# A change to a kernel

A Trainium2 kernel in raw Bass. Each change is traced through the code before it is run; then its result is given, and at the end why.

## The inputs

From the reference program:

~~~python
kernel_name = 'mk_conv_seq_d2_conv_nchw64_d6ac4a'
~~~

The reference program's inputs, by name, type and shape:

~~~text
x: float32 [8, 64, 256, 256]
L0_conv_gauss_kernel: float32 [9, 9]
L0_conv_w1: float32 [64, 32]
L0_conv_b1: float32 [32]
L0_conv_w2: float32 [32, 1]
L0_conv_b2: float32 [1]
L1_conv_Ws: float32 [9, 64]
L1_conv_bs: float32 [9]
L1_conv_W1: float32 [12, 64]
L1_conv_b1: float32 [12]
L1_conv_W2: float32 [576, 12]
L1_conv_b2: float32 [576]
L1_conv_std_ch: float32 [576]
L1_conv_Wc: float32 [64, 64, 3, 3]
L1_conv_bc: float32 [64]
~~~

## The kernel

This version passes the check below. Parts that the changes do not touch are left out, as marked.

~~~python
from contextlib import ExitStack
import numpy as np
import concourse.bass as bass
from concourse import mybir
ALU = mybir.AluOpType
ACT = mybir.ActivationFunctionType
F32 = mybir.dt.float32
BF16 = mybir.dt.bfloat16
AX_X = mybir.AxisListType.X
B, C, H, W = 8, 64, 256, 256
HID, MID = 32, 12
K0, R0 = 9, 4
ROWS = H // 2
BAND = 8
NBAND = ROWS // BAND
COLS = 64
NQ = W // COLS
NT = COLS // 16
# ... lines 19 to 24 stand in the diff
BLK = 2 * NT + 1
TAPS = 9
NC1 = ROWS // 2 + 1
NO1 = ROWS // 2
NPIX = H * W
STD_SPATIAL = 1.4142135623730951 / 3
EPS1 = 1e-10
NPOOL = 5
NDVE = TAPS - NPOOL
FAR = -1.0e30
# ... lines 35 to 40 stand in the diff
        def sb(name, shape, dt=F32):
            return ctx.enter_context(nc.sbuf_tensor(name, shape, dt))
        def sem(name):
            return ctx.enter_context(nc.semaphore(name))
        E = sb("image", [128, ER, EW])
        g_neg = sb("g_neg", [128, 2, 64])
        g81_neg = sb("g81_neg", [128, K0 * K0])
        sel_a_sb = sb("sel_a_sb", [AROWS, NV], BF16)
        ident_sb = sb("ident_sb", [128, 128])
        ident16_sb = sb("ident16_sb", [128, 128], BF16)
        w1_sb = sb("w1_sb", [128, 2 * HID])
        w2_sb = sb("w2_sb", [2 * HID, 2])
        ws_sb = sb("ws_sb", [128, FR])
        stats = sb("stats", [128, NBAND * NQ, 6])
        cols = sb("cols", [128, 64])
# ... lines 56 to 59 left out
        sums = cols[:, 16:24]
        pooled_c, h12_c = cols[:, 24:25], cols[0:MID, 25:26]
        cf = cols[:, 26:35]
        cm_c, css_c, csd_c, cr_c = (cols[:, i:i + 1] for i in range(35, 39))
# ... lines 64 to 70 stand in the diff
        xr = xreg[:, :].rearrange("p (r w) -> p r w", w=XW)
        at = 0
        xt_f, at = carve(work, at, 2 * BLK * 128)
        xt = xt_f.rearrange("p (n j s c) -> p n j s c", n=2, j=BLK, s=2)
        xb_f, at = carve(work, at, 3 * 384)
# ... lines 76 to 93 stand in the diff
        center_sb = work[0:FR, 1536:1536 + FR]
        bs_raw = work[0:FR, 1700:1701]
        at = 0
        y1_f, at = carve(xreg, at, 8 * EW)
        y1 = y1_f.rearrange("p (r w) -> p r w", w=EW)
        p_f, at = carve(xreg, at, NPOOL * 512)
        prod = p_f.rearrange("p (n f) -> p n f", n=NPOOL)
        suma, at = carve(xreg, at, 512)
        sumb, at = carve(xreg, at, 512)
        tmp_f, at = carve(xreg, at, 1024)
        tmp = tmp_f.rearrange("p (n f) -> p n f", n=2)
        sf_f, at = carve(xreg, at, TAPS * 64)
        sel_sf_sb = sf_f[0:AROWS, :].bitcast(BF16).rearrange("p (t m) -> p t m", t=TAPS)
        stage_f, at = carve(xreg, at, 1024)
        stage = stage_f.rearrange("p (n f) -> p n f", n=2)
        at = 0
        wconv_f, at = carve(work, at, TAPS * 128)
        wconv_sb = wconv_f.rearrange("p (t m) -> p t m", t=TAPS)
        mlp2_f, at = carve(work, at, TAPS * 128)
        mlp2_sb = mlp2_f[0:MID, :].rearrange("p (t m) -> p t m", t=TAPS)
        pair_f, at = carve(work, at, 256)
        pair_sb = pair_f.rearrange("p (k m) -> p k m", k=2)
        mlp1_sb, at = carve(work, at, MID)
        mb2_sb, at = carve(work, at, TAPS)
        std_sb, at = carve(work, at, TAPS + 1)
        ss_f, at = carve(work, at, 2 * 256)
        sf_st = ss_f[0:AROWS, :].bitcast(BF16).rearrange("p (n f) -> p n f", n=2)
        fs_f, at = carve(work, at, 512)
        fs = fs_f[0:FR, :]
        lifted, at = carve(work, at, 512)
        fx_f, at = carve(work, at, 2 * 72)
        fx = fx_f.rearrange("p (n v t) -> p n v t", n=2, t=TAPS)
        fq_f, at = carve(work, at, 3 * 72)
        fq, fn, fres = (fq_f[:, 72 * j:72 * j + 72] for j in range(3))
        fsum, at = carve(work, at, 8)
        fsd_f, at = carve(work, at, 16)
        fsd = fsd_f.rearrange("p (n v) -> p n v", n=2)
        frec, at = carve(work, at, 8)
        fp_f, at = carve(work, at, 192)
        f_parts = fp_f.bitcast(BF16).rearrange("p (j g v) -> p j g v", j=4, g=3)
# ... lines 134 to 141 stand in the diff
        fst_ps = banks[2][:, 128:384].bitcast(BF16)[0:AROWS]
        const_in = sem("const_in")
        setup_dve = sem("setup_dve")
        setup_pool = sem("setup_pool")
        center_ready = sem("center_ready")
        x_in = [sem(f"x_in{i}") for i in range(XSLOTS)]
        ring_free = sem("ring_free")
        pads_done = sem("pads_done")
        pad16_done = sem("pad16_done")
# ... lines 151 to 157 stand in the diff
        abc_ready, arg_done, exp_done, bands_done = (
            sem(n) for n in ("abc_ready", "arg_done", "exp_done", "bands_done"))
        rs_ready, rs_done, blur_done, e_done = (
            sem(n) for n in ("rs_ready", "rs_done", "blur_done", "e_done"))
        xb_done, xt_ready, xt_done = sem("xb_done"), sem("xt_ready"), sem("xt_done")
        stats_done, mv_done, pair_ready, nd = (
            sem(n) for n in ("stats_done", "mv_done", "pair_ready", "norm_steps"))
        nvar_done, nsd_done, ncoef_done = sem("nvar_done"), sem("nsd_done"), sem("ncoef_done")
        norm_act, norm_dve, sums_dve = sem("norm_act"), sem("norm_dve"), sem("sums_dve")
        pooled_done, mlp1_ready, h12_done, mlp2_ready = (
            sem(n) for n in ("pooled_done", "mlp1_ready", "h12_done", "mlp2_ready"))
        cf_steps, css_done, csd_done = sem("cf_steps"), sem("css_done"), sem("csd_done")
        fpad_done = sem("fpad_done")
        halo_in, l1_const = sem("halo_in"), sem("l1_const")
        f_ready, fs_done, fx_ready, fx_done, fq_done, fsum_done, fsd_done = (
            sem(n) for n in ("f_ready", "fs_done", "fx_ready", "fx_done", "fq_done", "fsum_done", "fsd_done"))
        feps_done, frec_done, fnorm_done, f_hi, f_res, f_mid, f_parts_done, f_turned, f_split = (
            sem(n) for n in ("feps_done", "frec_done", "fnorm_done", "f_hi", "f_res", "f_mid",
                             "f_parts_done", "f_turned", "f_split"))
        spread_ready, prod_done, suma_done, sumb_done = (
            sem(n) for n in ("spread_ready", "prod_done", "suma_done", "sumb_done"))
        y1_ready, y1_edge, conv_ready, out_done = (
            sem(n) for n in ("y1_ready", "y1_edge", "conv_ready", "out_done"))
        lifted_done = sem("lifted_done")
        stored = [sem("stored0"), sem("stored1")]
        N_CONST = 13
        block = ctx.enter_context(nc.Block())
        def x_loaded(b, i, kk):
            slot = kk % XSLOTS
            per_image = 32 * (5 if slot == 0 else 4)
            return x_in[slot], b * per_image + i * 32 + 32 * (kk // XSLOTS + 1)
        def pieces8(nn):
            first = BAND * nn + R0
# ... lines 191 to 196 stand in the diff
            for which, value in values:
                eng.wait_ge(which, value)
        @block.sync
        def _(sp):
            for dst, src in ((graw_sb, graw), (gin_sb, gin), (gout_sb, gout), (g81_neg[:, :], g81),
# ... lines 202 to 205 left out
                sp.dma_start(dst, src).then_inc(const_in, 16)
            def load_group(b, i, kk):
                static = isinstance(i, int)
                k = XSLOTS * i + kk
                slot = kk % XSLOTS
                img = x[bass.ds(b, 1)].rearrange("a c r w -> (a c) r w")
                for s in range(2):
                    lo, n, at = s * ROWS + BAND * k - R0, BAND, BAND * slot
                    if static and k == 0 and s == 0:
                        lo, n, at = 0, BAND - R0, at + R0
                    if static and k == NBAND and s == 1:
                        n = BAND - R0
                    src = img[:, lo:lo + n, :] if static else img[:, bass.ds(lo, n), :]
                    sp.dma_start(xr[C * s:C * s + C, at:at + n, R0:R0 + W], src).then_inc(x_in[slot], 16)
            with sp.Fori(0, B) as b:
# ... lines 221 to 223 left out
                def refill(i, kk):
                    hold(sp, (e_done, b * (NBAND * NQ) + i * (4 * NQ) + (kk - 4 + 1) * NQ))
# ... lines 226 to 230 left out
                hold(sp, (e_done, (b + 1) * (NBAND * NQ)))
                for dst, src in ((pair_sb, pair), (wconv_sb, wconv), (mlp1_sb, mlp1), (mlp2_sb, mlp2), (mb2_sb, mb2),
                                 (std_sb[:, 0:TAPS], stdch), (sel_sf_sb.bitcast(mybir.dt.uint16), sel_sf)):
                    sp.dma_start(dst, src).then_inc(l1_const, 16)
                hold(sp, (norm_act, 5 * b + 5), (norm_dve, 3 * b + 3))
                sp.dma_start(E[0:C, ROWS + 2:ROWS + 4, 1:1 + W], E[C:2 * C, 2:4, 1:1 + W]).then_inc(halo_in, 16)
                sp.dma_start(E[C:2 * C, 0:2, 1:1 + W], E[0:C, ROWS:ROWS + 2, 1:1 + W]).then_inc(halo_in, 16)
                with sp.Fori(0, NO1 // 2) as i:
                    for j in range(2):
                        hold(sp, (out_done, b * NO1 + 2 * i + (1 + j)))
                        dst = out[bass.ds(b, 1)].rearrange("a c r w -> (a c) r w")
                        for s in range(2):
                            src = stage[C * s:C * s + C, j, :].rearrange("p (r w) -> p r w", w=W)
                            sp.dma_start(dst[:, bass.ds(i * 4 + (s * ROWS + 2 * j), 2), :], src)\
# ... lines 245 to 247 left out
        def _(pe):
# ... lines 249 to 252 left out
            def hidden(b, i, nn, q):
                if not (isinstance(i, int) and 16 * i + 4 * nn + q == 0):
                    pe.wait_ge(h_done, b * 64 + i * 16 + (nn * 4 + q))
                dst = h_ps[0:2 * HID, :].rearrange("p (g r c) -> p g r c", g=8, r=BAND)
                parts = pieces8(nn % XSLOTS)
                for ring, row, n in parts:
                    src = xr[:, ring:ring + n, R0 + COLS * q:R0 + COLS * q + COLS]
                    mm = pe.matmul(dst[:, :, row:row + n, :], w1_sb[:, :],
                                   src.rearrange("p r (g c) -> p g r c", c=8), start=True, stop=True)
                mm.then_inc(h_ready, 1)
            def width(b, i, nn, q):
# ... lines 264 to 269 stand in the diff
                                   start=True, stop=True)
                if q == NQ - 1:
# ... lines 272 to 279 stand in the diff
                first = isinstance(i, int) and 4 * i + nn == 0 and q == 0 and g == 0
                if not first:
                    pe.wait_ge(xt_done, b * 192 + i * 48 + (nn * 12 + q * 3 + g))
                pe.wait_ge(xb_done, b * 192 + i * 48 + (nn * 12 + q * 3 + g + 1))
                for j in range(3):
                    mm = pe.transpose(xt_ps[:, 128 * j:128 * j + 128], xb[:, g, j, :], ident_sb[:, :])
                mm.then_inc(xt_ready, 1)
            def spread_a(b, i, nn, u, fresh=False):
# ... lines 288 to 290 left out
                if u == 0 or fresh:
                    pe.wait_ge(stack_done[0], b * NBAND + i * 4 + (nn + 1))
                for t in range(NT):
                    v = 2 * (NT * q + t) + s
                    mm = pe.matmul(abc_ps[u % 2][:, 128 * t:128 * t + 128],
                                   sel_a_sb[:, v:v + 1].to_broadcast([AROWS, 128]), a_st[:, nn % 2, 0, :],
                                   start=True, stop=True)
                mm.then_inc(abc_ready, 1)
            def spread_r(b, i, nn, q, first):
                if not first:
                    pe.wait_ge(rs_done, b * 64 + i * 16 + (nn * 4 + q))
                if q == 0:
                    pe.wait_ge(stack_done[1], b * NBAND + i * 4 + (nn + 1))
                for t in range(NT):
                    for s in range(2):
                        v = 2 * (NT * q + t) + s
                        mm = pe.matmul(rs_ps[C * s:C * s + C, 128 * t:128 * t + 128],
# ... lines 308 to 328 stand in the diff
                    pe.wait_ge(*x_loaded(b, i, nn + 2))
# ... lines 330 to 345 stand in the diff
                        if u == 1:
                            width(b, i, nn + 1, 1)
# ... lines 348 to 356 stand in the diff
                            hidden(b, i, nn + 1, 1)
# ... lines 358 to 368 stand in the diff
                rows = E[:, bass.ds(i * 8 + (2 * kk + 1), 2), 1:1 + W] if not isinstance(i, int) else \
                    E[:, 8 * i + 2 * kk + 1:8 * i + 2 * kk + 3, 1:1 + W]
                pe.matmul(f_ps[0:FR, :], ws_sb[:, :], rows, start=True, stop=True).then_inc(f_ready, 1)
            def turn_filters(b, i, kk):
# ... lines 373 to 376 left out
                for j in range(4):
                    mm = pe.transpose(fx_ps[:, FR * j:FR * j + FR], fs[:, 128 * j:128 * j + 128],
                                      ident_sb[0:FR, 0:FR])
                mm.then_inc(fx_ready, 1)
            def turn_split(b, i, kk):
# ... lines 382 to 386 left out
                for j in range(4):
                    mm = pe.transpose(fst_ps[:, 128 * j:128 * j + 128],
                                      f_parts[:, j].rearrange("p g v -> p (g v)"), ident16_sb[:, :])
                mm.then_inc(f_turned, 1)
# ... lines 391 to 397 left out
            def conv_tap(b, i, kk, t):
# ... lines 399 to 411 left out
                for row, n in ([(0, 2)] if r < 7 else [(0, 1), (1, 1)]):
                    ring = (r + row) % 8
                    mm = pe.matmul(cp[:, W * row:W * row + W * n], wconv_sb[:, t, :],
                                   y1[:, ring:ring + n, dx:dx + W],
                                   start=(t == 0), stop=(t == TAPS - 1), skip_group_check=True)
                if t == TAPS - 1:
                    mm.then_inc(conv_ready, 1)
# ... lines 419 to 430 left out
            with pe.Fori(0, B) as b:
# ... lines 432 to 435 left out
                for q in range(NQ):
                    hidden(b, 0, 0, q)
                    width(b, 0, 0, q)
                for g in range(3):
                    turn_blocks(b, 0, 0, 0, g)
                turn_parts(b, 0, 0, 0)
# ... lines 442 to 450 left out
                spread_r(b, 3, 3, NQ - 1, False)
# ... lines 452 to 465 left out
                for t in range(TAPS):
                    mm = pe.matmul(small_ps[:, 16 + t:17 + t], mlp2_sb[:, t, :], h12_c, start=True, stop=True)
                mm.then_inc(mlp2_ready, 1)
# ... lines 469 to 482 left out
        def _(act):
            act.wait_ge(const_in, 16 * N_CONST)
            def relu(b, i, nn, q):
                act.wait_ge(h_ready, b * 64 + i * 16 + (nn * 4 + q + 1))
                act.activation(h_sb, h_ps[0:2 * HID, :], ACT.Relu,
                               bias=b1_c[0:2 * HID]).then_inc(h_done, 1)
# ... lines 489 to 502 stand in the diff
                    act.wait_ge(blur_done, b * 64 + i * 16 + (nn * 4 + q))
                act.activation(rs_sb, rs_ps[:, :], ACT.Copy).then_inc(rs_done, 1)
            def keep_block(b, i, nn, q, g):
                act.wait_ge(xt_ready, b * 192 + i * 48 + (nn * 12 + q * 3 + g + 1))
                act.activation(xt[:, q % 2, 3 * g:3 * g + 3, :, 0:C],
                               xt_ps[:, 0:384].rearrange("p (j s c) -> p j s c", j=3, s=2),
# ... lines 509 to 545 stand in the diff
                    act.wait_ge(fx_ready, b * NC1 + i * 4 + kk)
                act.activation(fs, f_ps[0:FR, :], ACT.Identity, bias=bs_c[0:FR],
                               scale=STD_SPATIAL).then_inc(fs_done, 1)
            def filt_square(b, i, kk):
# ... lines 550 to 554 left out
            def filt_sqrt(b, i, kk):
                act.wait_ge(fsum_done, b * NC1 + i * 4 + (kk + 1))
                act.activation(fsd[:, kk % 2], fsum, ACT.Sqrt,
                               scale=1.0 / ((TAPS - 1) * STD_SPATIAL ** 2)).then_inc(fsd_done, 1)
# ... lines 559 to 570 left out
            def lift(b, i, kk):
# ... lines 572 to 574 left out
                act.activation(lifted, sumb, ACT.Relu, scale=-0.9).then_inc(lifted_done, 1)
# ... lines 576 to 584 left out
                if k + 1 < NC1:
                    filt_keep(b, i, kk + 1)
                lift(b, i, kk)
            with act.Fori(0, B) as b:
# ... lines 589 to 595 stand in the diff
                    weights(b, 0, 0, u)
                for nn in range(4):
                    band_steps(b, 0, nn, False)
                with act.Fori(1, 3) as i:
                    for nn in range(4):
                        band_steps(b, i, nn, False)
                for nn in range(4):
                    band_steps(b, 3, nn, nn == 3)
                keep_r(b, 3, 3, NQ - 1, False)
# ... lines 605 to 607 left out
                for j in range(5):
                    rows = E[:, 2 + 16 * j:18 + 16 * j, 1:1 + W]
                    act.activation(rows, rows, ACT.Identity, bias=nmr_c, scale=rstd_c,
                                   accum_out=sums[:, j:j + 1]).then_inc(norm_act, 1)
                act.wait_ge(mlp1_ready, b + 1)
                act.activation(h12_c, small_ps[0:MID, 8:9], ACT.Relu, bias=mb1_c[0:MID],
                               scale=1.0 / NPIX).then_inc(h12_done, 1)
# ... lines 615 to 619 left out
                act.activation(csd_c, css_c, ACT.Sqrt, scale=1.0 / (TAPS - 1)).then_inc(csd_done, 1)
# ... lines 621 to 632 left out
        def _(dve):
            dve.wait_ge(const_in, 16 * N_CONST)
            gflat = g_neg[:, :, :].rearrange("p k o -> p (k o)")
            dve.tensor_tensor(gflat, graw_sb, gin_sb, ALU.mult).then_inc(setup_dve, 1)
            dve.tensor_scalar(g81_neg[:, :], g81_neg[:, :], -1.0, None, ALU.mult).then_inc(setup_dve, 1)
            wv = ws_sb[:, :].rearrange("p (s t) -> p s t", t=TAPS)
            dve.tensor_reduce(wmean, wv, AX_X, ALU.add).then_inc(nd, 1)
            dve.wait_ge(setup_dve, 2)
            dve.scalar_tensor_tensor(gflat, gflat, -1.0, gout_sb, ALU.mult, ALU.add).then_inc(setup_dve, 1)
            dve.wait_ge(nd, 1)
            dve.tensor_scalar(wmean, wmean, -1.0 / TAPS, None, ALU.mult).then_inc(nd, 1)
            dve.wait_ge(nd, 2)
            dve.tensor_tensor(wv, wv, wmean.unsqueeze(2).to_broadcast([128, 2, TAPS]), ALU.add)\
               .then_inc(setup_dve, 1)
            dve.wait_ge(center_ready, 1)
            dve.tensor_scalar(bs_c[0:FR], small_ps[0:FR, 0:1], STD_SPATIAL, None, ALU.mult)\
# ... lines 649 to 651 left out
            def width_a(b, i, nn):
                dve.wait_ge(ks_ready, b * NBAND + i * 4 + (nn + 1))
                dve.tensor_scalar(ka, k_ps, b2_c, 0.0, ALU.add, ALU.max).then_inc(k1_done, 1)
                dve.wait_ge(k1_done, b * NBAND + i * 4 + (nn + 1))
                dve.tensor_scalar(kb, ka, 20.0, 1.0, ALU.mult, ALU.add).then_inc(k2_done, 1)
            def split(b, i, nn, k, src):
                n = b * NBAND + i * 4 + (nn + 1)
                if not (isinstance(i, int) and 4 * i + nn == 0):
                    dve.wait_ge(parts_turned[k], b * NBAND + i * 4 + nn)
                dve.tensor_copy(a_parts[:, k, 0], src).then_inc(hi_done[k], 1)
                dve.wait_ge(hi_done[k], n)
                dve.tensor_tensor(res_pix, src, a_parts[:, k, 0], ALU.subtract).then_inc(res_done[k], 1)
# ... lines 664 to 666 left out
                dve.tensor_tensor(a_parts[:, k, 2], res_pix, a_parts[:, k, 1], ALU.subtract)\
                   .then_inc(parts_done[k], 1)
            def width_b(b, i, nn):
                dve.wait_ge(ksq_done, b * NBAND + i * 4 + (nn + 1))
# ... lines 671 to 678 stand in the diff
            def keep_parts(b, i, nn, k):
                dve.wait_ge(parts_turned[k], b * NBAND + i * 4 + (nn + 1))
# ... lines 681 to 707 stand in the diff
                rows = slice(4 * BAND * i + r0, 4 * BAND * i + r0 + BAND) if isinstance(i, int) else \
                    bass.ds(i * (4 * BAND) + r0, BAND)
                at = slice(16 * i + 4 * nn + q, 16 * i + 4 * nn + q + 1) if isinstance(i, int) else \
                    bass.ds(i * 16 + (4 * nn + q), 1)
                dve.bn_stats(stats[:, at, :].rearrange("p a s -> p (a s)"), E[:, rows, 1 + c0:1 + c0 + COLS])\
                   .then_inc(stats_done, 1)
# ... lines 714 to 738 stand in the diff
                    dve.wait_ge(fsd_done, b * NC1 + i * 4 + kk)
                dve.tensor_reduce(fsum, fq.rearrange("p (v t) -> p v t", t=TAPS), AX_X, ALU.add)\
                   .then_inc(fsum_done, 1)
            def reciprocal(b, i, kk):
                n = b * NC1 + i * 4 + (kk + 1)
                dve.wait_ge(fsd_done, n)
                dve.tensor_scalar(fsd[:, kk % 2], fsd[:, kk % 2], EPS1, None, ALU.add).then_inc(feps_done, 1)
# ... lines 746 to 749 left out
            def tap(b, i, kk, t):
# ... lines 751 to 756 left out
                dst = prod[:, t, :] if t < NPOOL else sumb if t == NPOOL else tmp[:, t % 2, :]
                dy, dx = t // 3, t % 3
                r0 = 2 * kk + dy
                rows = slice(8 * i + r0, 8 * i + r0 + 2) if isinstance(i, int) else bass.ds(i * 8 + r0, 2)
                dve.scalar_tensor_tensor(dst.rearrange("p (r w) -> p r w", w=W),
                                         spread_ps[t % 3][:, :].rearrange("p (r w) -> p r w", w=W),
                                         cf[:, t:t + 1], E[:, rows, dx:dx + W], ALU.mult, ALU.mult)\
                   .then_inc(prod_done, 1)
            def add(b, i, kk, n, src, t):
# ... lines 766 to 768 left out
                dve.tensor_tensor(sumb, sumb, src, ALU.add).then_inc(sumb_done, 1)
            def final(b, i, kk):
# ... lines 771 to 774 left out
                rows = slice(8 * i + r0, 8 * i + r0 + 2) if isinstance(i, int) else bass.ds(i * 8 + r0, 2)
                dve.scalar_tensor_tensor(stage[:, (kk - 1) % 2, :].rearrange("p (r w) -> p r w", w=W),
                                         conv_ps[kk % 2][:, :].rearrange("p (r w) -> p r w", w=W),
                                         bconv_c, E[:, rows, 1:1 + W], ALU.add, ALU.add)\
                   .then_inc(out_done, 1)
            def l1_step(b, i, kk):
                k = 4 * i + kk if isinstance(i, int) else None
                for t in range(TAPS):
# ... lines 783 to 789 left out
                    if t > NPOOL + 1:
                        add(b, i, kk, t - NPOOL - 2, tmp[:, (t - 1) % 2, :], t - 1)
                add(b, i, kk, NDVE - 2, tmp[:, (TAPS - 1) % 2, :], TAPS - 1)
                dve.wait_ge(suma_done, b * ((NPOOL - 1) * NC1) + i * (4 * (NPOOL - 1)) + (NPOOL - 1) * (kk + 1))
                add(b, i, kk, NDVE - 1, suma, TAPS - 1)
# ... lines 795 to 803 stand in the diff
                    for nn in range(4):
                        band_steps(b, i, nn, False)
                for nn in range(4):
                    band_steps(b, 3, nn, nn == 3)
                enhance(b, 3, 3, NQ - 1)
# ... lines 809 to 814 left out
                dve.tensor_tensor(var_c, pv[:, 2:3], pv[:, 2:3], ALU.mult).then_inc(nd, 1)
                dve.wait_ge(nd, n0 + 2)
                dve.tensor_tensor(var_c, var_c, pv[:, 1:2], ALU.add).then_inc(nd, 1)
                dve.wait_ge(nd, n0 + 3)
                dve.tensor_scalar(var_c, var_c, 1e-5, None, ALU.add).then_inc(nvar_done, 1)
# ... lines 820 to 822 left out
                dve.tensor_scalar(nmr_c, pv[:, 0:1], -1.0, rstd_c, ALU.mult, ALU.mult).then_inc(ncoef_done, 1)
                dve.wait_ge(ncoef_done, b + 1)
                for j in range(5, 8):
                    rows = E[:, 2 + 16 * j:18 + 16 * j, 1:1 + W]
                    dve.tensor_scalar(rows, rows, rstd_c, nmr_c, ALU.mult, ALU.add).then_inc(norm_dve, 1)
                for j in range(5, 8):
                    dve.wait_ge(norm_dve, 3 * b + (j - 4))
                    dve.tensor_reduce(sums[:, j:j + 1], E[:, 2 + 16 * j:18 + 16 * j, 1:1 + W],
                                      mybir.AxisListType.XY, ALU.add).then_inc(sums_dve, 1)
                dve.wait_ge(norm_act, 5 * b + 5)
                dve.wait_ge(sums_dve, 3 * b + 3)
                dve.tensor_reduce(pooled_c, sums, AX_X, ALU.add).then_inc(pooled_done, 1)
                square_sum(b, 0, 0)
                c0 = b * 7
                dve.wait_ge(mlp2_ready, b + 1)
                dve.tensor_tensor(cc, small_ps[:, 16:16 + TAPS], mb2_sb, ALU.add).then_inc(cf_steps, 1)
                dve.wait_ge(cf_steps, c0 + 1)
                dve.tensor_reduce(cm_c, cc, AX_X, ALU.add).then_inc(cf_steps, 1)
                dve.wait_ge(cf_steps, c0 + 2)
                dve.tensor_scalar(cm_c, cm_c, -1.0 / TAPS, None, ALU.mult).then_inc(cf_steps, 1)
                dve.wait_ge(cf_steps, c0 + 3)
                dve.tensor_scalar(cc, cc, cm_c, None, ALU.add).then_inc(cf_steps, 1)
                dve.wait_ge(cf_steps, c0 + 4)
                dve.tensor_tensor(cf, cc, cc, ALU.mult).then_inc(cf_steps, 1)
                dve.wait_ge(cf_steps, c0 + 5)
                dve.tensor_reduce(css_c, cf, AX_X, ALU.add).then_inc(css_done, 1)
                dve.wait_ge(csd_done, b + 1)
                dve.tensor_scalar(csd_c, csd_c, EPS1, None, ALU.add).then_inc(cf_steps, 1)
                dve.wait_ge(cf_steps, c0 + 6)
                dve.reciprocal(cr_c, csd_c).then_inc(cf_steps, 1)
                dve.wait_ge(cf_steps, c0 + 7)
                dve.scalar_tensor_tensor(cf, cc, cr_c, std_sb[:, 0:TAPS], ALU.mult, ALU.mult)\
# ... lines 855 to 868 left out
        def _(pool):
            pool.wait_ge(setup_dve, 4)
            pool.wait_ge(center_ready, 1)
            pool.memset(E[:, 0:2, :], 0.0).then_inc(setup_pool, 1)
            pool.memset(E[:, ER - 2:ER, :], 0.0).then_inc(setup_pool, 1)
            pool.memset(E[:, 2:ER - 2, 0:1], 0.0).then_inc(setup_pool, 1)
            pool.memset(E[:, 2:ER - 2, EW - 1:EW], 0.0).then_inc(setup_pool, 1)
            def pack(b, i, nn, q):
                for g in range(3):
                    first = isinstance(i, int) and 4 * i + nn == 0 and q == 0
                    if not first:
                        hold(pool, (xt_ready, b * 192 + i * 48 + (nn * 12 + q * 3 + g - 2)))
                    c0 = COLS * q + 24 * g
                    dst = xb[:, g].rearrange("p j (r c) -> p j r c", c=8)
                    lo = BAND * (nn % XSLOTS)
                    parts = [(lo, 0, 16)] if nn % XSLOTS < XSLOTS - 1 else [(lo, 0, 8), (0, 8, 8)]
                    for ring, row, n in parts:
                        src = xr[:, ring:ring + n, c0:c0 + 24].rearrange("p r (j c) -> p j r c", c=8)
                        op = pool.tensor_copy(dst[:, :, row:row + n, :], src)
                    op.then_inc(xb_done, 1)
            def band_steps(b, i, nn, last):
                for q in range(NQ):
                    nq, nb = (q + 1, nn) if q + 1 < NQ else (0, nn + 1)
                    if nq == 0 and not last:
                        pool.wait_ge(*x_loaded(b, i, nb + 1))
# ... lines 894 to 897 left out
                    if isinstance(i, int) and 4 * i + nn == 13 and q == 0:
                        hold(pool, (e_done, b * 64 + 13 * NQ), (xb_done, b * 192 + (13 * 12 + 6)))
                        pool.memset(xr[C:2 * C, R0:BAND, R0:R0 + W], 0.0).then_inc(pad16_done, 1)
                        pool.wait_ge(pad16_done, b + 1)
            def split_f(b, i, kk):
# ... lines 903 to 908 left out
                res = fres.rearrange("p (j v) -> p j v", j=4)
# ... lines 910 to 914 left out
            def sum_a(b, i, kk):
# ... lines 916 to 920 left out
                pool.tensor_tensor(suma, prod[:, 0, :], prod[:, 1, :], ALU.add).then_inc(suma_done, 1)
                for t in range(2, NPOOL):
                    pool.wait_ge(prod_done, p0 + (t + 1))
                    pool.wait_ge(suma_done, s0 + (t - 1))
                    pool.tensor_tensor(suma, suma, prod[:, t, :], ALU.add).then_inc(suma_done, 1)
# ... lines 926 to 1052 left out
~~~

## The check

Each version is built for the chip and then run in the instruction-level simulator with its race detector on. The run must end, and the outputs must be finite and agree with the reference within bounds. A version can fail by a data race, a semaphore race, a deadlock, NaN or inf, wrong values, a read of memory that it has not written, or a refusal by the build. The simulator fills memory that was never written with NaN and refuses most reads of bytes that still belong to an earlier tile.

## Change 1, to the kernel above

~~~diff
--- before.py
+++ after.py
@@ -19,6 +19,8 @@
 NG = 2 * NT
 UB = 2 * NQ
 NV = 2 * NT * NQ
+PIECES = ((0, 11), (11, 22), (22, NV))
+VMAX = 11
 FR = 18
 XW = W + 2 * R0
 ER, EW = ROWS + 4, W + 2
@@ -35,6 +37,7 @@
 BF16_ONE = 0x3F80
 AROWS = 96
 XSLOTS = 4
+NBUF = 3
 def build(nc, x, graw, gin, gout, g81, sel_a, ident, ident16, w1, w2, pair, ws, bs, center,
           sel_sf, wconv, small, mlp1, mlp2, mb2, stdch, out):
     with ExitStack() as ctx:
@@ -64,7 +67,7 @@
         wmean = cols[:, 48:50]
         cc = cols[:, 54:63]
         xreg = sb("xreg", [128, XSLOTS * BAND * XW])
-        work = sb("work", [128, 8192])
+        work = sb("work", [128, 9216])
         def carve(region, start, n):
             assert start + n <= region.shape[1]
             return region[:, start:start + n], start + n
@@ -76,18 +79,17 @@
         xb = xb_f.rearrange("p (g j o) -> p g j o", g=3, j=3)
         h_f, at = carve(work, at, 512)
         h_sb = h_f[0:2 * HID, :]
-        band_f, at = carve(work, at, 2 * 1024)
-        band = band_f.rearrange("p (n g k o) -> p n g k o", n=2, g=NG, k=2)
+        band_f, at = carve(work, at, NBUF * 1024)
+        band = band_f.rearrange("p (n g k o) -> p n g k o", n=NBUF, g=NG, k=2)
         rs_sb, at = carve(work, at, 512)
-        blur_sb, at = carve(work, at, 512)
         as_f, at = carve(work, at, 2 * 2 * 64)
         a_st = as_f[0:AROWS, :].bitcast(BF16).rearrange("p (n k o) -> p n k o", n=2, k=2)
         sp_f, at = carve(work, at, 96)
         a_parts = sp_f.bitcast(BF16).rearrange("p (k g v) -> p k g v", k=2, g=3)
         pix_f, at = carve(work, at, 6 * NV)
         ka, kb, a_pix, s_pix, r_pix, res_pix = (pix_f[:, NV * j:NV * j + NV] for j in range(6))
-        junk_f, at = carve(work, at, 4 * K0 * K0)
-        junk = junk_f.rearrange("p (n w) -> p n w", n=4)
+        taps_f, at = carve(work, at, VMAX * K0 * K0)
+        taps = taps_f.rearrange("p (v w) -> p v w", w=K0 * K0)
         graw_sb = work[:, 0:128]
         gin_sb = work[:, 128:256]
         gout_sb = work[:, 256:384]
@@ -134,8 +136,8 @@
         banks = [ctx.enter_context(nc.psum_tensor(f"bank{i}", [128, 512], F32)) for i in range(8)]
         h_ps, pix_ps, xt_ps, low_ps, rs_ps = banks[0], banks[1], banks[2], banks[5:7], banks[7]
         abc_ps = banks[3:5]
-        k_ps = pix_ps[:, 0:NV]
-        turned_a = [ps[:, 0:64].bitcast(BF16)[0:AROWS] for ps in (h_ps, rs_ps)]
+        k_ps = pix_ps[:, 128:128 + NV]
+        turned_a = [ps[:, 0:64].bitcast(BF16)[0:AROWS] for ps in (h_ps, pix_ps)]
         spread_ps = [banks[0], banks[3], banks[4]]
         f_ps, conv_ps, small_ps = banks[1], banks[5:7], banks[7]
         fx_ps = banks[2][:, 0:72]
@@ -151,7 +153,8 @@
         h_ready, h_done = sem("h_ready"), sem("h_done")
         ks_ready, k1_done, k2_done, ksq_done, a_ready = (
             sem(n) for n in ("ks_ready", "k1_done", "k2_done", "ksq_done", "a_ready"))
-        s_ready, r_ready = sem("s_ready"), sem("r_ready")
+        taparg_done, tapexp_done, s_ready, r_ready = (
+            sem(n) for n in ("taparg_done", "tapexp_done", "s_ready", "r_ready"))
         hi_done, res_done, mid_done = ([sem(f"{n}{k}") for k in range(2)] for n in ("hi_done", "res_done", "mid_done"))
         parts_done, parts_turned, stack_done = (
             [sem(f"{n}{k}") for k in range(2)] for n in ("parts_done", "parts_turned", "stack_done"))
@@ -191,6 +194,8 @@
             if nn < XSLOTS - 1:
                 return [(first, 0, BAND)]
             return [(first, 0, R0), (0, R0, R0)]
+        def buffer(nn, u):
+            return (UB * nn + u) % NBUF
         def hold(eng, *waits):
             values = [(which, eng.to_reg(value)) for which, value in waits]
             eng.wait_ge(const_in, 16 * N_CONST)
@@ -264,6 +269,7 @@
                 pe.wait_ge(h_done, b * 64 + i * 16 + (nn * 4 + q + 1))
                 if q == 0 and not (isinstance(i, int) and i == 0 and nn == 0):
                     pe.wait_ge(k1_done, b * NBAND + i * 4 + nn)
+                    pe.wait_ge(stack_done[1], b * NBAND + i * 4 + nn)
                 for t in range(NT):
                     v = 2 * (NT * q + t)
                     mm = pe.matmul(k_ps[:, v:v + 2], h_sb[:, 128 * t:128 * t + 128], w2_sb[:, :],
@@ -272,8 +278,6 @@
                     mm.then_inc(ks_ready, 1)
             def turn_parts(b, i, nn, k):
                 pe.wait_ge(parts_done[k], b * NBAND + i * 4 + (nn + 1))
-                if k and not (isinstance(i, int) and 4 * i + nn == 0):
-                    pe.wait_ge(rs_done, b * 64 + i * 16 + nn * 4)
                 pe.transpose(turned_a[k], a_parts[:, k].rearrange("p g v -> p (g v)"), ident16_sb[:, :])\
                   .then_inc(parts_turned[k], 1)
             def turn_blocks(b, i, nn, q, g):
@@ -308,21 +312,23 @@
                                        sel_a_sb[:, v:v + 1].to_broadcast([AROWS, C]), a_st[:, nn % 2, 1, :],
                                        start=True, stop=True)
                 mm.then_inc(rs_ready, 1)
-            def blur(b, i, nn, u, first):
+            def blur(b, i, nn, u, first, blocks):
                 s, q = u % 2, u // 2
-                pe.wait_ge(exp_done, b * 128 + i * 32 + (nn * 8 + u + 1))
-                if s == 0:
+                if blocks[0] == 0:
+                    pe.wait_ge(exp_done, b * 128 + i * 32 + (nn * 8 + u + 1))
+                if s == 0 and blocks[0] == 0:
                     pe.wait_ge(xt_done, b * 192 + i * 48 + (nn * 12 + q * 3 + 3))
                     if not (first and q < 2):
                         pe.wait_ge(blur_done, b * 64 + i * 16 + (nn * 4 + q - 1))
-                moving = band[:, u % 2].rearrange("p g k o -> p (g k o)")
-                for j in range(BLK):
+                moving = band[:, buffer(nn, u)].rearrange("p g k o -> p (g k o)")
+                for j in range(*blocks):
                     lo, hi = max(0, 128 * j - 64), min(128 * NG, 128 * j + 64)
                     out_lo, out_hi = max(0, 64 * (j - 1)), min(64 * NG, 64 * (j + 1))
                     mm = pe.matmul(low_ps[q % 2][C * s:C * s + C, out_lo:out_hi], xt[:, q % 2, j, s, :],
                                    moving[:, lo:hi], start=(j == 0), stop=(j == BLK - 1),
                                    skip_group_check=True)
-                mm.then_inc(bands_done, 1)
+                if blocks[1] == BLK:
+                    mm.then_inc(bands_done, 1)
             def band_steps(b, i, nn, last):
                 first = isinstance(i, int) and 4 * i + nn == 0
                 if not last:
@@ -330,16 +336,13 @@
                     if isinstance(i, int) and 4 * i + nn + 2 == NBAND:
                         pe.wait_ge(pad16_done, b + 1)
                 for u in range(UB):
+                    q = u // 2
+                    nq, nb = (q + 1, nn) if q + 1 < NQ else (0, nn + 1)
+                    more = not (last and q + 1 == NQ)
                     if u + 2 < UB:
                         spread_a(b, i, nn, u + 2)
                     elif not last:
                         spread_a(b, i, nn + 1, u + 2 - UB)
-                    if u == 1:
-                        turn_parts(b, i, nn, 1)
-                    if u % 2 == 0 and u:
-                        spread_r(b, i, nn, u // 2 - 1, first and u == 2)
-                    elif u == 0 and not first:
-                        spread_r(b, i, nn - 1, NQ - 1, False)
                     if not last:
                         if u == 0:
                             hidden(b, i, nn + 1, 0)
@@ -348,9 +351,14 @@
                             hidden(b, i, nn + 1, 2)
                         if u == 2:
                             width(b, i, nn + 1, 3)
-                        if u == 5:
-                            turn_parts(b, i, nn + 1, 0)
-                    blur(b, i, nn, u, first)
+                    blur(b, i, nn, u, first, (0, 5))
+                    if u == 0:
+                        turn_parts(b, i, nn, 1)
+                    if u == 5 and not last:
+                        turn_parts(b, i, nn + 1, 0)
+                    if more:
+                        turn_blocks(b, i, nb, nq, 0 if u % 2 == 0 else 2)
+                    blur(b, i, nn, u, first, (5, BLK))
                     if not last:
                         if u == 0:
                             width(b, i, nn + 1, 0)
@@ -358,11 +366,12 @@
                         if u == 1:
                             width(b, i, nn + 1, 2)
                             hidden(b, i, nn + 1, 3)
-                    q = u // 2
-                    nq, nb = (q + 1, nn) if q + 1 < NQ else (0, nn + 1)
-                    if not (last and q + 1 == NQ):
-                        for g in ((0, 1) if u % 2 == 0 else (2,)):
-                            turn_blocks(b, i, nb, nq, g)
+                    if u % 2 == 0 and u:
+                        spread_r(b, i, nn, q - 1, first and u == 2)
+                    elif u == 0 and not first:
+                        spread_r(b, i, nn - 1, NQ - 1, False)
+                    if more and u % 2 == 0:
+                        turn_blocks(b, i, nb, nq, 1)
             def filters(b, i, kk):
                 if not (isinstance(i, int) and 4 * i + kk == 0):
                     pe.wait_ge(fs_done, b * NC1 + i * 4 + kk)
@@ -489,14 +498,11 @@
             def square(b, i, nn):
                 act.wait_ge(k2_done, b * NBAND + i * 4 + (nn + 1))
                 act.activation(ka, kb, ACT.Square, scale=float(4.5 ** -0.5)).then_inc(ksq_done, 1)
-            def weight_sums(b, i, nn, v0, v1):
-                if v0 == 0:
-                    act.wait_ge(a_ready, b * NBAND + i * 4 + (nn + 1))
-                for v in range(v0, v1):
-                    if not (isinstance(i, int) and 4 * i + nn == 0 and v < 4):
-                        act.wait_ge(s_ready, b * (NBAND * NV) + i * (4 * NV) + (nn * NV + v - 3))
-                    act.activation(junk[:, v % 4], g81_neg[:, :], ACT.Exp, scale=a_pix[:, v:v + 1],
-                                   accum_out=s_pix[:, v:v + 1]).then_inc(s_ready, 1)
+            def tap_weights(b, i, nn, k):
+                v0, v1 = PIECES[k]
+                act.wait_ge(taparg_done, b * (NBAND * 3) + i * 12 + (nn * 3 + k + 1))
+                t = taps[:, 0:v1 - v0].rearrange("p v w -> p (v w)")
+                act.activation(t, t, ACT.Exp).then_inc(tapexp_done, 1)
             def keep_r(b, i, nn, q, first):
                 act.wait_ge(rs_ready, b * 64 + i * 16 + (nn * 4 + q + 1))
                 if not first:
@@ -509,37 +515,35 @@
                                ACT.Copy).then_inc(xt_done, 1)
             def weights(b, i, nn, u):
                 act.wait_ge(arg_done, b * 128 + i * 32 + (nn * 8 + u + 1))
-                t = band[:, u % 2].rearrange("p g k o -> p (g k o)")
+                t = band[:, buffer(nn % 4, u)].rearrange("p g k o -> p (g k o)")
                 act.activation(t, t, ACT.Exp).then_inc(exp_done, 1)
             def band_steps(b, i, nn, last):
                 first = isinstance(i, int) and 4 * i + nn == 0
                 for u in range(UB):
-                    if u % 2 == 0 and u:
-                        keep_r(b, i, nn, u // 2 - 1, first and u == 2)
-                    elif u == 0 and not first:
-                        keep_r(b, i, nn - 1, NQ - 1, False)
-                    if not last:
-                        if u == 0:
-                            relu(b, i, nn + 1, 0)
-                            relu(b, i, nn + 1, 1)
-                        if u == 1:
-                            relu(b, i, nn + 1, 2)
-                            relu(b, i, nn + 1, 3)
-                        if u == 3:
-                            square(b, i, nn + 1)
                     q = u // 2
                     nq, nb = (q + 1, nn) if q + 1 < NQ else (0, nn + 1)
                     more = not (last and q + 1 == NQ)
-                    if more:
-                        keep_block(b, i, nb, nq, 0 if u % 2 == 0 else 2)
+                    if not last and u < 2:
+                        relu(b, i, nn + 1, 2 * u)
                     if u + 2 < UB:
                         weights(b, i, nn, u + 2)
                     elif not last:
                         weights(b, i, nn + 1, u + 2 - UB)
+                    if more:
+                        keep_block(b, i, nb, nq, 0 if u % 2 == 0 else 2)
+                    if not last:
+                        if u < 2:
+                            relu(b, i, nn + 1, 2 * u + 1)
+                        if u == 3:
+                            square(b, i, nn + 1)
+                        if u in (5, 6, 7):
+                            tap_weights(b, i, nn + 1, u - 5)
+                    if u % 2 == 0 and u:
+                        keep_r(b, i, nn, q - 1, first and u == 2)
+                    elif u == 0 and not first:
+                        keep_r(b, i, nn - 1, NQ - 1, False)
                     if more and u % 2 == 0:
                         keep_block(b, i, nb, nq, 1)
-                    if not last and u >= 4:
-                        weight_sums(b, i, nn + 1, 8 * (u - 4), 8 * (u - 3))
             def filt_bias(b, i, kk):
                 act.wait_ge(f_ready, b * NC1 + i * 4 + (kk + 1))
                 if not (isinstance(i, int) and 4 * i + kk == 0):
@@ -589,7 +593,8 @@
                 for q in range(NQ):
                     relu(b, 0, 0, q)
                 square(b, 0, 0)
-                weight_sums(b, 0, 0, 0, NV)
+                for k in range(3):
+                    tap_weights(b, 0, 0, k)
                 for g in range(3):
                     keep_block(b, 0, 0, 0, g)
                 for u in range(2):
@@ -671,8 +676,19 @@
                 dve.reciprocal(a_pix, ka).then_inc(a_ready, 1)
                 dve.wait_ge(a_ready, b * NBAND + i * 4 + (nn + 1))
                 split(b, i, nn, 0, a_pix)
+            def tap_argument(b, i, nn, k):
+                v0, v1 = PIECES[k]
+                if not (isinstance(i, int) and 4 * i + nn == 0 and k == 0):
+                    dve.wait_ge(s_ready, b * (NBAND * 3) + i * 12 + (nn * 3 + k))
+                dve.tensor_tensor(taps[:, 0:v1 - v0], g81_neg[:, :].unsqueeze(1).to_broadcast([128, v1 - v0, K0 * K0]),
+                                  a_pix[:, v0:v1].unsqueeze(2).to_broadcast([128, v1 - v0, K0 * K0]), ALU.mult)\
+                   .then_inc(taparg_done, 1)
+            def tap_sum(b, i, nn, k):
+                v0, v1 = PIECES[k]
+                dve.wait_ge(tapexp_done, b * (NBAND * 3) + i * 12 + (nn * 3 + k + 1))
+                dve.tensor_reduce(s_pix[:, v0:v1], taps[:, 0:v1 - v0], AX_X, ALU.add).then_inc(s_ready, 1)
             def sum_reciprocal(b, i, nn):
-                dve.wait_ge(s_ready, b * (NBAND * NV) + i * (4 * NV) + (nn + 1) * NV)
+                dve.wait_ge(s_ready, b * (NBAND * 3) + i * 12 + (nn * 3 + 3))
                 dve.reciprocal(r_pix, s_pix).then_inc(r_ready, 1)
                 dve.wait_ge(r_ready, b * NBAND + i * 4 + (nn + 1))
                 split(b, i, nn, 1, r_pix)
@@ -681,27 +697,30 @@
                 dve.tensor_copy(a_st[:, nn % 2, k, :], turned_a[k]).then_inc(stack_done[k], 1)
             def argument(b, i, nn, u):
                 dve.wait_ge(abc_ready, b * 128 + i * 32 + (nn * 8 + u + 1))
-                if not (isinstance(i, int) and 32 * i + 8 * nn + u < 2):
-                    dve.wait_ge(bands_done, b * 128 + i * 32 + (nn * 8 + u - 1))
+                if not (isinstance(i, int) and 32 * i + 8 * nn + u < NBUF):
+                    back = 2 if 8 * (nn % 4) + u < 2 else NBUF
+                    dve.wait_ge(bands_done, b * 128 + i * 32 + (nn * 8 + u + 1 - back))
                 a = abc_ps[u % 2][:, :].rearrange("p (g o) -> p g o", g=NG)
-                dve.tensor_tensor(band[:, u % 2], g_neg[:, :, :].unsqueeze(1).to_broadcast([128, NG, 2, 64]),
+                dve.tensor_tensor(band[:, buffer(nn % 4, u)], g_neg[:, :, :].unsqueeze(1).to_broadcast([128, NG, 2, 64]),
                                   a.unsqueeze(2).to_broadcast([128, NG, 2, 64]), ALU.mult)\
                    .then_inc(arg_done, 1)
             def enhance(b, i, nn, q):
                 done = b * 64 + i * 16 + (nn * 4 + q + 1)
                 dve.wait_ge(rs_done, done)
                 dve.wait_ge(bands_done, b * 128 + i * 32 + (nn * 8 + 2 * q + 2))
-                dve.tensor_tensor(blur_sb, low_ps[q % 2][:, :], rs_sb, ALU.mult).then_inc(blur_done, 1)
-                dve.wait_ge(blur_done, done)
-                src = blur_sb.rearrange("p (g r c) -> p g r c", g=8, r=BAND)
                 c0 = COLS * q
-                for ring, row, n in pieces8(nn % XSLOTS):
-                    res = xr[:, ring:ring + n, R0 + c0:R0 + c0 + COLS].rearrange("p r (g c) -> p g r c", c=8)
+                def place(row, n):
                     r0 = BAND * nn + row + 2
                     rows = slice(4 * BAND * i + r0, 4 * BAND * i + r0 + n) if isinstance(i, int) else \
                         bass.ds(i * (4 * BAND) + r0, n)
-                    dst = E[:, rows, 1 + c0:1 + c0 + COLS].rearrange("p r (g c) -> p g r c", c=8)
-                    op = dve.tensor_tensor(dst, src[:, :, row:row + n, :], res, ALU.add)
+                    return E[:, rows, 1 + c0:1 + c0 + COLS].rearrange("p r (g c) -> p g r c", c=8)
+                dve.tensor_tensor(place(0, BAND), low_ps[q % 2][:, :].rearrange("p (g r c) -> p g r c", g=8, r=BAND),
+                                  rs_sb.rearrange("p (g r c) -> p g r c", g=8, r=BAND), ALU.mult)\
+                   .then_inc(blur_done, 1)
+                dve.wait_ge(blur_done, done)
+                for ring, row, n in pieces8(nn % XSLOTS):
+                    res = xr[:, ring:ring + n, R0 + c0:R0 + c0 + COLS].rearrange("p r (g c) -> p g r c", c=8)
+                    op = dve.tensor_tensor(place(row, n), place(row, n), res, ALU.add)
                 op.then_inc(e_done, 1)
                 dve.wait_ge(e_done, done)
                 r0 = BAND * nn + 2
@@ -714,25 +733,30 @@
             def band_steps(b, i, nn, last):
                 first = isinstance(i, int) and 4 * i + nn == 0
                 for u in range(UB):
+                    if u + 2 < UB:
+                        argument(b, i, nn, u + 2)
+                    elif not last:
+                        argument(b, i, nn + 1, u + 2 - UB)
                     if u == 0:
-                        sum_reciprocal(b, i, nn)
-                    if u == 1:
                         keep_parts(b, i, nn, 1)
+                    if u % 2 and u > 1:
+                        enhance(b, i, nn, (u - 3) // 2)
+                    elif u == 1 and not first:
+                        enhance(b, i, nn - 1, NQ - 1)
                     if not last:
                         if u == 3:
                             width_a(b, i, nn + 1)
                         if u == 4:
                             width_b(b, i, nn + 1)
+                            tap_argument(b, i, nn + 1, 0)
                         if u == 5:
                             keep_parts(b, i, nn + 1, 0)
-                    if u + 2 < UB:
-                        argument(b, i, nn, u + 2)
-                    elif not last:
-                        argument(b, i, nn + 1, u + 2 - UB)
-                    if u % 2 and u > 1:
-                        enhance(b, i, nn, (u - 3) // 2)
-                    elif u == 1 and not first:
-                        enhance(b, i, nn - 1, NQ - 1)
+                        if u in (5, 6):
+                            tap_sum(b, i, nn + 1, u - 5)
+                            tap_argument(b, i, nn + 1, u - 4)
+                        if u == 7:
+                            tap_sum(b, i, nn + 1, 2)
+                            sum_reciprocal(b, i, nn + 1)
             def square_sum(b, i, kk):
                 dve.wait_ge(fq_done, b * NC1 + i * 4 + (kk + 1))
                 if not (isinstance(i, int) and 4 * i + kk == 0):
@@ -795,9 +819,14 @@
             with dve.Fori(0, B) as b:
                 width_a(b, 0, 0)
                 width_b(b, 0, 0)
-                keep_parts(b, 0, 0, 0)
-                for u in range(2):
-                    argument(b, 0, 0, u)
+                for k in range(3):
+                    tap_argument(b, 0, 0, k)
+                    if k == 0:
+                        keep_parts(b, 0, 0, 0)
+                        for u in range(2):
+                            argument(b, 0, 0, u)
+                    tap_sum(b, 0, 0, k)
+                sum_reciprocal(b, 0, 0)
                 for nn in range(4):
                     band_steps(b, 0, nn, False)
                 with dve.Fori(1, 3) as i:
~~~

### Trace

1. Hunks in diff order.
 - Constants `PIECES`, `VMAX` and `NBUF = 3` are added. `work` grows from 8192 to 9216 columns.
 - `band` goes from 2 to 3 buffers, `blur_sb` is dropped, and `junk` becomes `taps`.
 - `k_ps` moves to columns 128:160 of bank 1, and `turned_a[1]` moves from bank 7 to bank 1.
 - Semaphores `taparg_done` and `tapexp_done` are added. `buffer(nn, u)` is added.
 - PE: `width` gains a `stack_done[1]` wait, `turn_parts` loses its `rs_done` wait, `blur` is split in two, and `band_steps` is reordered.
 - ACT: `weight_sums` becomes `tap_weights`, in the prologue too, `weights` uses `buffer`, and `band_steps` is reordered.
 - DVE: `tap_argument` and `tap_sum` are added, `s_ready` now counts 3 per band, `argument` waits differently, `enhance` writes into `E`, and `band_steps` and the prologue change.

2. Space. `NT = 4`, `BLK = 9`, `NV = 32`. Carving `work`: xt 2304, xb to 3456, h to 3968, band to 7040, rs to 7552, a_st to 7808, a_parts to 7904, pix to 8096, taps (11*81 = 891) to 8987. This is below 9216.
 Bytes per partition: E 132*258*4 = 136224, xreg 33792, work 36864, and the small tensors 512+324+64+512+256+256+8+72+1536+256 = 3796. The total is 210676. The Trainium skill gives about 208 KiB usable, so about 2,100 bytes remain. Lines 56 to 59 are not printed, so the sum is not fully closed, but the printed tensors fit.

3. Could three band buffers collide where the index restarts every four bands? 32 % 3 = 2, so step 30 uses buffer 0, step 31 buffer 1 and step 29 buffer 2.
 - Step 32 takes buffer 0 with `back = 2`: `bands_done` >= 31, so blur 30 is done.
 - Step 33 takes buffer 1: >= 32, so blur 31 is done.
 - Step 34 takes buffer 2, last used at step 29, and with back 3 waits for 32.
 - A middle step, 11, waits for 9, which is blur 8, the same buffer.
 The three engines index alike (`nn % 4` where nn can be 4). The reuse is ordered.

4. Bank 1 now holds both `k_ps` and `turned_a[1]`. Can PE write `k_ps` while DVE copies `turned_a[1]`? `width(b, i, nn + 1, 0)` waits `stack_done[1]` >= `i * 4 + nn + 1`, which `keep_parts(nn, 1)` raises. In the other direction, `turn_parts(nn, 1)` waits `parts_done[1]`, which follows `width_a(nn)` through `k1_done`. The `stack_done[1]` wait closes this one.

5. `taps` reuse. `tap_argument(k)` waits `s_ready` >= `nn * 3 + k`, so the previous sum has finished. `tap_sum` waits `tapexp_done`, and `tap_weights` waits `taparg_done`. Pieces 11, 11 and 10 cover all 32 columns of `s_pix`, and `sum_reciprocal` waits for 3 per band. The data are ordered. The operands are SBUF tensors with broadcast steps in free dims.

6. The prologue, where this new chain meets the other queues. Do the three engines' orders agree for b = 0, band 0?
 DVE: `tap_argument(b, 0, 0, 0)` raises `taparg_done` to 1. Then, under `if k == 0:`, comes `keep_parts(b, 0, 0, 0)`, whose first line is `dve.wait_ge(parts_turned[k], b * NBAND + i * 4 + (nn + 1))`, that is `parts_turned[0]` >= 1. Only after it come the two arguments, `tap_sum(0)` and `tap_argument(1)`.

7. Who raises `parts_turned[0]`? Only `turn_parts`. In the PE prologue it stands after
 `for g in range(3): turn_blocks(b, 0, 0, 0, g)`.
 In `turn_blocks`, `first` needs `g == 0`. For g = 1 the line `pe.wait_ge(xt_done, b * 192 + i * 48 + (nn * 12 + q * 3 + g))` asks for `xt_done` >= 1, and for g = 2 it asks for >= 2. PE therefore needs at least two `keep_block` completions before `turn_parts`.

8. Who raises `xt_done`? Only `keep_block` on ACT. The ACT prologue is four relus, `square(b, 0, 0)`, then
 `for k in range(3): tap_weights(b, 0, 0, k)`,
 and only then `for g in range(3): keep_block(b, 0, 0, 0, g)`. `tap_weights(0)` passes with `taparg_done` = 1. `tap_weights(1)` waits `taparg_done` >= 0 + 0 + (0 + 1 + 1) = 2.

9. The values at the standstill are `taparg_done` 1, `tapexp_done` 1, `xt_ready` 1 (from g = 0), `xt_done` 0, `parts_done[0]` 1 and `parts_turned[0]` 0.
 - ACT waits for `taparg_done` 2, which DVE raises after `keep_parts`.
 - DVE waits for `parts_turned[0]` 1, which PE raises after `turn_blocks` g = 1 and g = 2.
 - PE waits for `xt_done` 1, which ACT raises after `tap_weights(2)`.
 This is a cycle of three.

10. Does anything break it? Could an unseen line between these calls help? The PE lines from the `hidden`/`width` loop to `turn_parts` are printed contiguously. The DVE prologue stands whole in the diff, and so does ACT's order from `square` to `keep_block`. The waits are in program order on each queue, and no other printed line increments `taparg_done`, `xt_done` or `parts_turned[0]`.
 The replaced `weight_sums` waited only on `a_ready` and its own `s_ready`, so ACT formerly reached `keep_block` without needing DVE to pass `keep_parts`. The cycle comes with the per-piece exchange.

11. Is an earlier failure possible? Before this point only constants, relus, `width_a`, `width_b` and the first tap product run. `width` in band 0 skips its new wait because `i == 0 and nn == 0`. `taps` is written before `tap_weights(0)` reads it. No earlier race shows.

12. The steady loop, briefly. At u = 5, DVE's `keep_parts(nn + 1, 0)` needs PE's `turn_parts` after the first half of blur 5. PE's preceding `turn_blocks` need ACT keeps from u = 4 and before, and ACT's `tap_weights(0)` needs only DVE's u = 4. That part has no cycle. `enhance` writes the product into `E`, waits `blur_done`, then adds in place at identical addresses, which is ordered.

13. Weighing. The steady state, the buffers and bank 1 appear ordered. The prologue of the first image holds a closed cycle ACT → DVE → PE → ACT with fixed counts, met on every schedule before any output is written. The forecast is a hang.

Verdict before the run: it deadlocks (chance of passing: 3 in 100).

### Result

The version deadlocked.

~~~text
DeadlockException: Deadlock detected!
simulate(): machine quiescent with 8 timeline(s) still parked — deadlock:
  Core 0: DVE waits for PE, PE waits for ACT, ACT waits for DVE.
  The program has branches, so an instruction said to be still to come may never run.
  Core 0: DVE is stuck at I-7052 (TensorCopy, kernel.py:697): parts_turned0 (Sem130) is 0 and must be >= 1. PE I-416 (Matmult, kernel.py:281) would add 1, but comes 9 instructions after I-399, where PE is stuck; 11 more instructions would add to it.
  Core 0: PE is stuck at I-399 (RegisterAlu, just before kernel.py:289): xt_done (Sem144) is 0 and must be >= 1. ACT I-5166 (Activation, kernel.py:513) would add 1, but comes 4 instructions after I-5156, where ACT is stuck; 143 more instructions would add to it.
  Core 0: ACT is stuck at I-5156 (Activation, kernel.py:505): taparg_done (Sem118) is 1 and must be >= 2. DVE I-7050 (TensorTensor, kernel.py:683) adds 1 on each pass of its loop, and DVE is stuck in that loop at I-7052; 35 more instructions would add to it.
  Core 0: SP is stuck at I-11531 (FusedRegOps, just before kernel.py:224): e_done (Sem141) is 0 and must be >= 4. DVE I-7120 (TensorTensor, kernel.py:723) would add 1, but comes 33 instructions after I-7052, where DVE is stuck; 47 more instructions would add to it.
  Core 0: PL is stuck at I-10184 (TensorCopy, kernel.py:916): xt_ready (Sem143) is 1 and must be >= 2. PE I-396 (Matmult, kernel.py:289) add
~~~

## Trying a fix

Steps 6 to 10 found this cycle: DVE stands at `parts_turned0` 0 of 1, PE at `xt_done` 0 of 1, ACT at `taparg_done` 1 of 2. With DVE's and PE's orders left as they are, ACT must raise `xt_done` before it asks DVE for the second tap piece; moving its `keep_block` loop alone supplies that. The last PL line is cut.

~~~diff
--- before.py
+++ after.py
@@ -594,8 +594,8 @@
                     relu(b, 0, 0, q)
                 square(b, 0, 0)
+                for g in range(3):
+                    keep_block(b, 0, 0, 0, g)
                 for k in range(3):
                     tap_weights(b, 0, 0, k)
-                for g in range(3):
-                    keep_block(b, 0, 0, 0, g)
                 for u in range(2):
                     weights(b, 0, 0, u)
~~~

The three `keep_block` calls need only `xt_ready`, so PE can reach `turn_parts`, DVE can leave `keep_parts`, and both `argument` calls come before `tap_sum(0)`. `xt` is written earlier, but still behind PE's transposes, so earlier PE reads of that region are ordered. No count or space total changes. The steady loop recounts without a cycle, also at `back = 2`. What remains is a fault behind left-out lines or in the in-place `enhance`; a pass is likely. Chance of passing: 84 in 100.

The patched version passed the check.

The run confirms that the cycle is gone and the check is met, in the simulator only; the patched version was not run on a chip. The patch cures the fault and weakens no wait. By the printed lines, moving DVE's `keep_parts(b, 0, 0, 0)` and its two `argument` calls behind `sum_reciprocal(b, 0, 0)` would also break the cycle; that order was not run, and lines 664 to 666 of `split` are left out.

## Why change 1 failed

The rule comes from the code: each queue meets its waits in the order written. Before the change `weight_sums` waited only for `a_ready` and its own `s_ready`, so ACT reached its `keep_block` calls without needing anything that DVE issues after `keep_parts`. A chip would hang too: the Trainium skill names an unsatisfiable set of semaphore waits as a cause of hangs. The failing version was not run on a chip.

The trace in hindsight. Steps 6 to 9 decided it, and they hold. The memory total 210676 and the carve end 8987 recount correctly. Step 2 left its space sum open because of lines 56 to 59, which are left out; the build accepted it. The pass of the patched version bears out, for the simulator only, what the trace says of buffer reuse, bank 1 and the steady loop; no run tested those hunks alone. Step 11's list of what runs before the standstill is too short: `square`, the first `tap_weights`, Pool's `pack` and PE's first transposes run as well, as step 9's `tapexp_done` 1 and `xt_ready` 1 show. Its conclusion is not affected.

To carry over. When one long step on a queue is cut into pieces that hand back and forth with another engine, write out each engine's order, the prologue included, and check whether a wait between two pieces depends, directly or through other engines, on work that the first queue issues only after that wait.
